# Splitting the last expert's down projection, output sum and store of the final chunk into smaller pieces

A Trainium2 kernel in raw Bass, reviewed for correctness before it was run.

## The reference

~~~python
import numpy as np
import jax
import jax.numpy as jnp
def _softmax(x, axis=-1):
    return jax.nn.softmax(x, axis=axis)
def _gelu(x):
    return jax.nn.gelu(x, approximate=True)
def _silu(x):
    return jax.nn.silu(x)
def _sigmoid(x):
    return jax.nn.sigmoid(x)
def _layernorm(x, axis=-1, eps=1e-05):
    m = jnp.mean(x, axis=axis, keepdims=True)
    v = jnp.var(x, axis=axis, keepdims=True)
    return (x - m) / jnp.sqrt(v + eps)
def _scatter_add(tgt, idx, src, axis=0):
    return tgt.at[idx].add(src)
def _segment_sum(src, seg, n):
    return jax.ops.segment_sum(src, seg, n)
kernel_name = 'mk_prb_d1_jaxref_r8_f050e0'
def setup_inputs(seed: int=0):
    np.random.seed(seed)
    _w = jnp.asarray
    def _L0_attn_setup():
        import jax, jax.numpy as jnp
        import numpy as np
        NUM_HEADS = 16
        EPS = 1e-12
        def _l2norm(t):
            n = jnp.sqrt(jnp.sum(t * t, axis=-1, keepdims=True))
            return t / jnp.maximum(n, EPS)
        key = jax.random.key(seed)
        kx, kq, kk, kv = jax.random.split(key, 4)
        B, S, E = (2, 256, 128)
        head_dim = E // NUM_HEADS
        bound = 1.0 / np.sqrt(E)
        x = jax.random.normal(kx, (B, S, E), dtype=jnp.float32)
        Wq = jax.random.uniform(kq, (E, E), dtype=jnp.float32, minval=-bound, maxval=bound)
        Wk = jax.random.uniform(kk, (E, E), dtype=jnp.float32, minval=-bound, maxval=bound)
        Wv = jax.random.uniform(kv, (E, E), dtype=jnp.float32, minval=-bound, maxval=bound)
        g_scale = jnp.asarray(np.sqrt(head_dim), dtype=jnp.float32)
        return {'x': x, 'Wq': Wq, 'Wk': Wk, 'Wv': Wv, 'g_scale': g_scale}
    _L0_attn_in = _L0_attn_setup()
    def _L0_ffn_setup():
        import jax, jax.numpy as jnp
        import numpy as np
        DIM = 128
        N_HEADS = 16
        N_KV_HEADS = 4
        HEAD_DIM = DIM // N_HEADS
        N_REP = N_HEADS // N_KV_HEADS
        N_EXPERTS = 4
        TOP_K = 2
        HIDDEN = 3 * DIM
        EPS = 1.1920928955078125e-07
        def _rmsnorm(x, g):
            var = jnp.mean(jnp.square(x), axis=-1, keepdims=True)
            return x * jax.lax.rsqrt(var + EPS) * g
        def _rotate_half(x):
            x1, x2 = jnp.split(x, 2, axis=-1)
            return jnp.concatenate([-x2, x1], axis=-1)
        def _rope_tables(S):
            inv_freq = 1.0 / 10000.0 ** (jnp.arange(0, HEAD_DIM, 2, dtype=jnp.float32) / HEAD_DIM)
            freqs = jnp.arange(S, dtype=jnp.float32)[:, None] * inv_freq[None, :]
            emb = jnp.concatenate([freqs, freqs], axis=-1)
            return (jnp.cos(emb), jnp.sin(emb))
        def _attention(x, wq, wk, wv, wo):
            B, S, D = x.shape
            q = (x @ wq).reshape(B, S, N_HEADS, HEAD_DIM).transpose(0, 2, 1, 3)
            k = (x @ wk).reshape(B, S, N_KV_HEADS, HEAD_DIM).transpose(0, 2, 1, 3)
            v = (x @ wv).reshape(B, S, N_KV_HEADS, HEAD_DIM).transpose(0, 2, 1, 3)
            cos, sin = _rope_tables(S)
            q = q * cos + _rotate_half(q) * sin
            k = k * cos + _rotate_half(k) * sin
            k = jnp.repeat(k, N_REP, axis=1)
            v = jnp.repeat(v, N_REP, axis=1)
            scores = jnp.einsum('bhqd,bhkd->bhqk', q, k) / jnp.sqrt(jnp.float32(HEAD_DIM))
            causal = jnp.tril(jnp.ones((S, S), dtype=bool))
            scores = jnp.where(causal, scores, -jnp.inf)
            attn = jax.nn.softmax(scores, axis=-1)
            out = jnp.einsum('bhqk,bhkd->bhqd', attn, v)
            return out.transpose(0, 2, 1, 3).reshape(B, S, D) @ wo
        def _moe(x, gate, w1, w2, w3):
            B, S, D = x.shape
            xf = x.reshape(-1, D)
            probs = jax.nn.softmax(xf @ gate, axis=-1)
            w, idx = jax.lax.top_k(probs, TOP_K)
            w = w / jnp.sum(w, axis=-1, keepdims=True)
            oh = jax.nn.one_hot(idx, N_EXPERTS, dtype=xf.dtype)
            comb = jnp.einsum('nk,nke->ne', w, oh)
            out = jnp.zeros_like(xf)
            for e in range(N_EXPERTS):
                h = jax.nn.silu(xf @ w1[e]) * (xf @ w3[e])
                out = out + comb[:, e:e + 1] * (h @ w2[e])
            return out.reshape(B, S, D)
        key = jax.random.key(seed)
        ks = jax.random.split(key, 12)
        s = 0.02
        B, S = (2, 256)
        return {'x': jax.random.normal(ks[0], (B, S, DIM), jnp.float32), 'g1': jnp.ones((DIM,), jnp.float32), 'g2': jnp.ones((DIM,), jnp.float32), 'wq': jax.random.normal(ks[1], (DIM, N_HEADS * HEAD_DIM), jnp.float32) * s, 'wk': jax.random.normal(ks[2], (DIM, N_KV_HEADS * HEAD_DIM), jnp.float32) * s, 'wv': jax.random.normal(ks[3], (DIM, N_KV_HEADS * HEAD_DIM), jnp.float32) * s, 'wo': jax.random.normal(ks[4], (N_HEADS * HEAD_DIM, DIM), jnp.float32) * s, 'gate': jax.random.normal(ks[5], (DIM, N_EXPERTS), jnp.float32) * s, 'w1': jax.random.normal(ks[6], (N_EXPERTS, DIM, HIDDEN), jnp.float32) * s, 'w2': jax.random.normal(ks[7], (N_EXPERTS, HIDDEN, DIM), jnp.float32) * s, 'w3': jax.random.normal(ks[8], (N_EXPERTS, DIM, HIDDEN), jnp.float32) * s}
    _L0_ffn_in = _L0_ffn_setup()
    _d = {'L0_attn_x': _L0_attn_in['x'], 'L0_attn_Wq': _L0_attn_in['Wq'], 'L0_attn_Wk': _L0_attn_in['Wk'], 'L0_attn_Wv': _L0_attn_in['Wv'], 'L0_attn_g_scale': _L0_attn_in['g_scale'], 'L0_ffn_g1': _L0_ffn_in['g1'], 'L0_ffn_g2': _L0_ffn_in['g2'], 'L0_ffn_wq': _L0_ffn_in['wq'], 'L0_ffn_wk': _L0_ffn_in['wk'], 'L0_ffn_wv': _L0_ffn_in['wv'], 'L0_ffn_wo': _L0_ffn_in['wo'], 'L0_ffn_gate': _L0_ffn_in['gate'], 'L0_ffn_w1': _L0_ffn_in['w1'], 'L0_ffn_w2': _L0_ffn_in['w2'], 'L0_ffn_w3': _L0_ffn_in['w3']}
    _x0 = _d['L0_attn_x']
    _d['L0_attn_x'] = jax.random.normal(jax.random.fold_in(jax.random.key(seed), 1), (2, 1024, 128), dtype=_x0.dtype)
    del _x0
    return _d
def reference(L0_attn_x, L0_attn_Wq, L0_attn_Wk, L0_attn_Wv, L0_attn_g_scale, L0_ffn_g1, L0_ffn_g2, L0_ffn_wq, L0_ffn_wk, L0_ffn_wv, L0_ffn_wo, L0_ffn_gate, L0_ffn_w1, L0_ffn_w2, L0_ffn_w3):
    def _L0_attn_ref(x, Wq, Wk, Wv, g_scale):
        import jax, jax.numpy as jnp
        import numpy as np
        NUM_HEADS = 16
        EPS = 1e-12
        def _l2norm(t):
            n = jnp.sqrt(jnp.sum(t * t, axis=-1, keepdims=True))
            return t / jnp.maximum(n, EPS)
        B, S, E = x.shape
        H = NUM_HEADS
        D = E // H
        q = (x @ Wq.T).reshape(B, S, H, D).transpose(0, 2, 1, 3)
        k = (x @ Wk.T).reshape(B, S, H, D).transpose(0, 2, 1, 3)
        v = (x @ Wv.T).reshape(B, S, H, D).transpose(0, 2, 1, 3)
        q = _l2norm(q)
        k = _l2norm(k)
        scores = g_scale * jnp.einsum('bhqd,bhkd->bhqk', q, k)
        attn = jax.nn.softmax(scores, axis=-1)
        out = jnp.einsum('bhqk,bhkd->bhqd', attn, v)
        out = out.transpose(0, 2, 1, 3).reshape(B, S, E)
        return out
    def _L0_ffn_ref(x, g1, g2, wq, wk, wv, wo, gate, w1, w2, w3):
        import jax, jax.numpy as jnp
        import numpy as np
        DIM = 128
        N_HEADS = 16
        N_KV_HEADS = 4
        HEAD_DIM = DIM // N_HEADS
        N_REP = N_HEADS // N_KV_HEADS
        N_EXPERTS = 4
        TOP_K = 2
        HIDDEN = 3 * DIM
        EPS = 1.1920928955078125e-07
        def _rmsnorm(x, g):
            var = jnp.mean(jnp.square(x), axis=-1, keepdims=True)
            return x * jax.lax.rsqrt(var + EPS) * g
        def _rotate_half(x):
            x1, x2 = jnp.split(x, 2, axis=-1)
            return jnp.concatenate([-x2, x1], axis=-1)
        def _rope_tables(S):
            inv_freq = 1.0 / 10000.0 ** (jnp.arange(0, HEAD_DIM, 2, dtype=jnp.float32) / HEAD_DIM)
            freqs = jnp.arange(S, dtype=jnp.float32)[:, None] * inv_freq[None, :]
            emb = jnp.concatenate([freqs, freqs], axis=-1)
            return (jnp.cos(emb), jnp.sin(emb))
        def _attention(x, wq, wk, wv, wo):
            B, S, D = x.shape
            q = (x @ wq).reshape(B, S, N_HEADS, HEAD_DIM).transpose(0, 2, 1, 3)
            k = (x @ wk).reshape(B, S, N_KV_HEADS, HEAD_DIM).transpose(0, 2, 1, 3)
            v = (x @ wv).reshape(B, S, N_KV_HEADS, HEAD_DIM).transpose(0, 2, 1, 3)
            cos, sin = _rope_tables(S)
            q = q * cos + _rotate_half(q) * sin
            k = k * cos + _rotate_half(k) * sin
            k = jnp.repeat(k, N_REP, axis=1)
            v = jnp.repeat(v, N_REP, axis=1)
            scores = jnp.einsum('bhqd,bhkd->bhqk', q, k) / jnp.sqrt(jnp.float32(HEAD_DIM))
            causal = jnp.tril(jnp.ones((S, S), dtype=bool))
            scores = jnp.where(causal, scores, -jnp.inf)
            attn = jax.nn.softmax(scores, axis=-1)
            out = jnp.einsum('bhqk,bhkd->bhqd', attn, v)
            return out.transpose(0, 2, 1, 3).reshape(B, S, D) @ wo
        def _moe(x, gate, w1, w2, w3):
            B, S, D = x.shape
            xf = x.reshape(-1, D)
            probs = jax.nn.softmax(xf @ gate, axis=-1)
            w, idx = jax.lax.top_k(probs, TOP_K)
            w = w / jnp.sum(w, axis=-1, keepdims=True)
            oh = jax.nn.one_hot(idx, N_EXPERTS, dtype=xf.dtype)
            comb = jnp.einsum('nk,nke->ne', w, oh)
            out = jnp.zeros_like(xf)
            for e in range(N_EXPERTS):
                h = jax.nn.silu(xf @ w1[e]) * (xf @ w3[e])
                out = out + comb[:, e:e + 1] * (h @ w2[e])
            return out.reshape(B, S, D)
        x = x + _attention(_rmsnorm(x, g1), wq, wk, wv, wo)
        x = x + _moe(_rmsnorm(x, g2), gate, w1, w2, w3)
        return x
    x = L0_attn_x
    xn = _layernorm(x, axis=-1)
    x = x + _L0_attn_ref(xn, L0_attn_Wq, L0_attn_Wk, L0_attn_Wv, L0_attn_g_scale) + _L0_ffn_ref(xn, L0_ffn_g1, L0_ffn_g2, L0_ffn_wq, L0_ffn_wk, L0_ffn_wv, L0_ffn_wo, L0_ffn_gate, L0_ffn_w1, L0_ffn_w2, L0_ffn_w3)
    return x
_drawn_inputs = setup_inputs
def setup_inputs(seed=0):
    import zlib
    import numpy as np
    out = dict(_drawn_inputs(seed))
    spreads = {'L0_ffn_g1': (1.0, 0.6), 'L0_ffn_g2': (1.0, 0.6)}
    factors = {'L0_ffn_wq': 8.0,
     'L0_ffn_wk': 8.0,
     'L0_ffn_wv': 8.0,
     'L0_ffn_wo': 8.0,
     'L0_ffn_gate': 8.0,
     'L0_ffn_w1': 8.0,
     'L0_ffn_w2': 8.0,
     'L0_ffn_w3': 8.0,
     'L0_attn_Wq': 8.0,
     'L0_attn_Wk': 8.0,
     'L0_attn_Wv': 8.0}
    for name, (base, spread) in spreads.items():
        noise = np.random.default_rng([zlib.crc32(name.encode()), seed]).standard_normal(out[name].shape)
        drawn = base * np.exp(spread * noise) if base else spread * noise
        out[name] = jnp.asarray(drawn.astype(out[name].dtype))
    for name, factor in factors.items():
        out[name] = (out[name] * factor).astype(out[name].dtype)
    return out
~~~

## The kernel before

This version passed the check below.

Parts that the change does not touch are left out, as marked.

~~~python
from contextlib import ExitStack
import concourse.bass as bass
from concourse import mybir
F32 = mybir.dt.float32
F32R = mybir.dt.float32r
ALU = mybir.AluOpType
ACT = mybir.ActivationFunctionType
AX = mybir.AxisListType
P = 128
BATCH, SEQ, DIM = 2, 1024, 128
TILES = BATCH * SEQ // P
SEQ_TILES = SEQ // P
CT = 4
CHUNKS = TILES // CT
CHUNK = CT * P
HEADS, KV_HEADS, HD = 16, 4, 8
GROUP = 4
GROUPS = HEADS // GROUP
ITERS = BATCH * GROUPS
EXPERTS, HIDDEN = 4, 384
HT = HIDDEN // P
QK_HEADS = 2 * HEADS
ROPE_HEADS = HEADS + KV_HEADS
GROUP_ROPE = GROUP + 1
QK_COLS, ROPE_COLS, V_COLS = 2 * DIM, ROPE_HEADS * HD, DIM + KV_HEADS * HD
LN_EPS, RMS_EPS, NORM_EPS = 1e-5, 1.1920928955078125e-07, 1e-12
COS_BOUND = 64.0
MASKED = -1e30
BIG = 3e38
BANK = 512
HALVES = 2
HALF_COLS = HALVES * HD
PRODUCT_ROWS = 4 * HD
MAX_ROWS = PRODUCT_ROWS + 1
SHIFT_ROW = PRODUCT_ROWS + 1
SCORE_ROWS = 64
HEAD_ROWS = 64
COS_GROUP_COLS = GROUP * HALF_COLS
ROPE_GROUP_COLS = GROUP_ROPE * HALF_COLS
PAIRS = ((0, 1), (2, 3))
ALL = (0, 1, 2, 3)
COS, CAUSAL = 0, 1
ALL_STEPS = [(COS, half, j, pair, half * BANK, BANK) for half in range(2) for j in range(SEQ_TILES) for pair in PAIRS]
COS_STEPS = len(ALL_STEPS)
# ... lines 45 to 49 left out
STEPS = len(ALL_STEPS)
UNITS, UNIT_OF_STEP, LAST_STEP = [], [], []
# ... lines 52 to 58 left out
UNITS_AN_ITERATION = len(UNITS)
COS_UNITS = sum(u[0] == COS for u in UNITS)
MASKS = SEQ_TILES
PROB_SLOTS = 4
EARLY_WARM_UP, BETWEEN_CHUNKS, WARM_UP = 28, 6, 6
LAST_OF_HALF = [n for n, u in enumerate(UNITS) if n + 1 == len(UNITS) or UNITS[n + 1][:2] != u[:2]]
# ... lines 65 to 80 left out
UNIT_STEP = unit_steps(ITERS)
UNITS_AT = {}
for _n, _step in enumerate(UNIT_STEP):
    UNITS_AT.setdefault(_step, []).append(_n)
END = UNIT_STEP[-1] + 1
MAX_FILLS = [((4, 0, 512, False),), ((5, 0, 512, False),), ((6, 0, 512, False),), ((7, 0, 512, False),),
             ((0, 0, 128, True), (2, 0, 384, True)), ((1, 0, 256, True), (5, 512, 256, True)), ((3, 0, 512, True),),
             ((4, 512, 128, True), (6, 512, 384, True)), ((7, 512, 512, True),)]
MAX_JOBS = [(pair, fill) for fill in range(len(MAX_FILLS)) for pair in range(2)]
EARLY = 10
FIRST_JOBS = [("rope", 0, 0), ("rope", 0, 1)]
EARLY_STEPS = (30, 32, 34, 35, 41, 42, 46, 48, 49, 51)
MAX_STEPS = (8, 10, 12, 14, 16, 18, 19, 22)
FIRST_MAX_STEPS = (4, 5, 7, 8, 10, 11, 13, 14, 16, 17, 19, 20, 21, 22, 23, 25, 26, 27)
# ... lines 95 to 112 left out
JOBS = [(-1, 0, job) for job in FIRST_JOBS]
# ... lines 114 to 116 left out
JOBS_AT = {}
for _n, (_step, _place, _job) in enumerate(JOBS):
    JOBS_AT.setdefault((_step, _place), []).append(_n)
SLOTS = ((0, 1), (2, 3))
AUX_BANKS = (5, 6, 7)
SLOT, STEP_READ = [], []
FIRST_FILL, FILL_BANK, FILL_READ = [], [], []
# ... lines 124 to 148 left out
FILLS = len(FILL_BANK)
JOB_OF = {job: n for n, (step, place, job) in enumerate(JOBS)}
# ... lines 151 to 153 left out
WEIGHT_STEPS = 21
LAID = {"cos": 16 * 5 * GROUP, "rope": 16 * (2 * GROUP + 6), "neg_max": 16 * GROUP}
def build(nc, x, wq_cos, wk_cos, wv_cos, g_scale, g1, g2, wq, wk, wv, wo, gate, w1, w2, w3,
          cos_table, sin_table, out):
    ctx = ExitStack()
    with ctx:
        def sb(name, shape, dt=F32):
            return ctx.enter_context(nc.sbuf_tensor(name, shape, dt))
        def sem(name):
            return ctx.enter_context(nc.semaphore(name))
# ... lines 164 to 175 left out
        mask_q = sb("mask_q", [P, BANK])
        stat = sb("stat", [P, TILES, 6])
        s_mean, s_diff, s_var = sb("s_mean", [P, TILES]), sb("s_diff", [P, TILES]), sb("s_var", [P, TILES])
        roots = sb("roots", [P, 2, TILES])
        scales = sb("scales", [P, 2, TILES])
        parts_cos = sb("parts_cos", [P, TILES * QK_HEADS * HALF_COLS])
        parts_rope = sb("parts_rope", [P, TILES * ROPE_HEADS * HALF_COLS])
        v_cos = sb("v_cos", [P, TILES * DIM])
        v_causal = sb("v_causal", [P, TILES * KV_HEADS * HD])
        q_cos_t = [sb(f"q_cos_t{i}", [P, 2, SEQ]) for i in range(2)]
        k_cos_t = [sb(f"k_cos_t{i}", [P, 2, SEQ]) for i in range(2)]
# ... lines 187 to 199 left out
        att_cos = sb("att_cos", [P, SEQ_TILES, GROUP * HD])
        att_causal = sb("att_causal", [P, TILES, DIM])
        probs = sb("probs", [P, PROB_SLOTS, GROUP, BANK])
        masked_scores = sb("masked_scores", [P, 2, BANK], mybir.dt.bfloat16)
        w_1 = parts_cos[:, 0:EXPERTS * HIDDEN].rearrange("p (e h) -> p e h", e=EXPERTS)
        w_3 = parts_cos[:, EXPERTS * HIDDEN:2 * EXPERTS * HIDDEN].rearrange("p (e h) -> p e h", e=EXPERTS)
        w_2 = parts_rope[:, 0:EXPERTS * HIDDEN].rearrange("p (e d) -> p e d", d=DIM)
        room = probs[:, :, :, :].rearrange("p a h s -> p (a h s)")
        def part(start, size):
# ... lines 209 to 218 left out
        att_t = [parts_rope[:, EXPERTS * HIDDEN + i * CHUNK:EXPERTS * HIDDEN + (i + 1) * CHUNK] for i in range(2)]
        xf_t = part(0, TILES * P)
        hidden = [part(2048 + 1536 * i, HT * CHUNK).rearrange("p (h n) -> p h n", h=HT) for i in range(2)]
        gated = [part(5120 + 512 * i, CHUNK) for i in range(2)]
        logits_of_batch = [part(6144 + 512 * b, CHUNK) for b in range(BATCH)]
        sum_sq = s_mean
        logits = sb("logits", [P, TILES, EXPERTS])
        g_exp, g_rank = sb("g_exp", [P, TILES, EXPERTS]), sb("g_rank", [P, TILES, EXPERTS])
        g_cmp = sb("g_cmp", [P, 6, TILES])
        comb = sb("comb", [P, TILES * EXPERTS])
        neg_abs_g = sb("neg_abs_g", [P, 1])
        cos_shift, shift_parts, shift_rows = sb("cos_shift", [P, 1]), sb("shift_parts", [P, 2]), sb("shift_rows", [P, 2])
        unused = sb("unused", [P, 9])
        ps = ctx.enter_context(nc.psum_tensor("ps", [P, 8, BANK], F32))
# ... lines 233 to 235 left out
        def slot(n):
            return ps[:, SLOTS[SLOT[n]][0]:SLOTS[SLOT[n]][0] + 2, :]
        x_landed = [sem(f"x_landed{i}") for i in range(CHUNKS)]
        wqkv_landed = sem("wqkv_landed")
        small_landed = sem("small_landed")
# ... lines 241 to 270 left out
        first_rows_in_psum = sem("first_rows_in_psum")
        first_rows_copied = sem("first_rows_copied")
        other_rows_copied = sem("other_rows_copied")
        choices_made = sem("choices_made")
        scores_ready = sem("scores_ready")
        probs_ready = sem("probs_ready")
        masked_zeroed = sem("masked_zeroed")
        value_units_done = sem("value_units_done")
        sums_copied = sem("sums_copied")
        aux_filled = sem("aux_filled")
        aux_read = sem("aux_read")
        neg_max_steps = sem("neg_max_steps")
        recips_ready = sem("recips_ready")
        rope_laid = [sem(f"rope_laid{i}") for i in range(2)]
        cos_laid = [sem(f"cos_laid{i}") for i in range(2)]
        neg_max_laid = sem("neg_max_laid")
        v_cos_padded = sem("v_cos_padded")
        v_causal_padded = sem("v_causal_padded")
        ffn_in_done = {n: sem("ffn_in_" + n) for n in (
            "transposed", "copied", "projected", "residual", "squares", "squares_summed", "cos_added", "all_added")}
        gating_done = {n: sem("gating_" + n) for n in (
            "mean_squares", "rms", "rms_inverse", "normalised", "transposed", "copied", "products", "logits_copied",
            "logits_transposed", "weight_steps", "logit_exps")}
        experts_done = {n: sem("experts_" + n) for n in (
            "up_products", "silus", "hidden", "down_products", "outputs_summed", "stored")}
        block = ctx.enter_context(nc.Block())
        def step_scores(n):
            kind, half, j, heads, q0, width = ALL_STEPS[n % STEPS]
            if len(heads) == 2:
                return slot(n)[:, :, 0:width]
            return slot(n)[:, :, 0:2 * width].rearrange("p i (a n) -> p i a n", a=2)
        def unit_probs(unit):
            return probs[:, unit % PROB_SLOTS, :, :]
        def step_probs(n):
            it, step = divmod(n, STEPS)
            kind, half, j, heads, q0, width = ALL_STEPS[step]
            lo = q0 - half * BANK
            to = unit_probs(it * UNITS_AN_ITERATION + UNIT_OF_STEP[step])
            if len(heads) == 2:
                return to[:, heads[0]:heads[0] + 2, lo:lo + width]
            return to[:, :, lo:lo + width].rearrange("p (a i) n -> p i a n", i=2)
        def halves_of(c):
            width_cos, width_rope = CT * QK_HEADS * HALF_COLS, CT * ROPE_HEADS * HALF_COLS
            return [flat[:, c * width:(c + 1) * width].rearrange("p (h s d) -> p s h d", s=HALVES, d=HD)
                    for flat, width in ((parts_cos, width_cos), (parts_rope, width_rope))]
        def cos_parts_of(it, a, t):
            at = ((it // GROUPS * SEQ_TILES + a * CT + t) * GROUPS + it % GROUPS) * 2 * COS_GROUP_COLS
            return parts_cos[:, at:at + 2 * COS_GROUP_COLS]
        def first_rows(i, half):
# ... lines 320 to 324 left out
        def _(sp):
            for c in range(CHUNKS):
                b, t0 = divmod(c * CT, SEQ_TILES)
                src = x[b, t0 * P:(t0 + CT) * P, :].rearrange("(t p) d -> p t d", p=P)
                dst = x_tok[:, c * CHUNK:(c + 1) * CHUNK].rearrange("p (t d) -> p t d", t=CT)
                sp.dma_start(dst, src).then_inc(x_landed[c], 16)
            sp.dma_start(g1_col[:, :], g1).then_inc(small_landed, 16)
            sp.dma_start(g2_col[:, :], g2).then_inc(small_landed, 16)
            sp.dma_start(g_col[:, :], g_scale).then_inc(small_landed, 16)
            sp.dma_start(cos_t[:, :], cos_table).then_inc(tables_landed, 16)
            sp.dma_start(sin_t[:, :], sin_table).then_inc(tables_landed, 16)
            sp.dma_start(w_o[:, :], wo).then_inc(rest_landed, 16)
            sp.dma_start(w_gate[:, 0:EXPERTS], gate).then_inc(rest_landed, 16)
            def copy_rows(signal, to, row, of, first, rows):
                sp.dma_start(to[row:row + rows, :], of[first:first + rows, :]).then_inc(signal, 16)
            def lay_out_queries(signal, to, of):
                for h in range(GROUP):
# ... lines 342 to 348 left out
            def lay_out_cos(it):
                sp.wait_ge(aux_read, fills_through("cos", it, 1))
                if it >= 2:
                    sp.wait_ge(scores_ready, (it - 2) * STEPS + COS_STEPS)
                signal = cos_laid[it % 2]
                if it == 1:
                    sp.wait_ge(rows_cleared, 6)
                for h in range(GROUP):
                    first = h % 2 * HEAD_ROWS
# ... lines 358 to 362 left out
            def lay_out_rope(it):
                sp.wait_ge(aux_read, fills_through("rope", it, 1))
                if it >= 2:
                    sp.wait_ge(scores_ready, (it - 1) * STEPS)
                if it < 2:
                    sp.wait_ge(rows_cleared, 2 * it + 2)
                for i in range(2):
                    lay_out_key(rope_laid[it % 2], k_causal_t[it % 2], i * HEAD_ROWS, parts_t["rope"], COS_GROUP_COLS)
                lay_out_queries(rope_laid[it % 2], q_causal_t[it % 2], parts_t["rope"])
            lay_out_rope(0)
            for it in range(ITERS):
                if it < ITERS - 1:
                    lay_out_rope(it + 1)
                if it == GROUPS:
                    sp.dma_start(w_1, w1.rearrange("e i h -> i e h")).then_inc(expert_weights_landed, 16)
                    sp.dma_start(w_3, w3.rearrange("e i h -> i e h")).then_inc(expert_weights_landed, 16)
                    sp.dma_start(w_2, w2.rearrange("e (h i) d -> i (e h) d", i=P)).then_inc(expert_weights_landed, 16)
                sp.wait_ge(aux_read, fills_through("neg_max", it, 0))
                for h in range(GROUP):
                    row = (h % 2) * HEAD_ROWS + SHIFT_ROW
                    sp.dma_start(q_causal_t[it % 2][row:row + 2, h // 2, :], neg_max_t[16 * h:16 * h + 16, :])\
                      .then_inc(neg_max_laid, 16)
                if it < ITERS - 1:
                    lay_out_cos(it + 1)
            for c in range(CHUNKS):
                b, t0 = divmod(c * CT, SEQ_TILES)
                dst = out[b, t0 * P:(t0 + CT) * P, :].rearrange("(t p) d -> p t d", p=P)
                sp.wait_ge(experts_done["outputs_summed"], (c + 1) * EXPERTS + 2)
                sp.dma_start(dst, x_tok[:, c * CHUNK:(c + 1) * CHUNK].rearrange("p (t d) -> p t d", t=CT))\
                  .then_inc(experts_done["stored"], 16)
            sp.wait_ge(experts_done["stored"], 16 * CHUNKS)
        @block.gpsimd
        def _(pool):
            pool.memset(ident[:, :], 0.0).then_inc(constants_made, 1)
            pool.memset(mask_q[:, :], 0.0).then_inc(constants_made, 1)
            pool.wait_ge(constants_made, 2)
            pool.affine_select(out=ident[:, :], in_=ident[:, :], compare_op=ALU.not_equal, fill=1.0,
                               base=0, pattern=[[-1, P]], channel_multiplier=1).then_inc(constants_made, 1)
            diagonal = mask_q[:, BANK - P:BANK]
            pool.affine_select(out=diagonal, in_=diagonal, compare_op=ALU.is_ge, fill=MASKED,
                               base=0, pattern=[[-1, P]], channel_multiplier=1).then_inc(constants_made, 1)
            pool.memset(v_cos_pad[:, :, :, HD:], 0.0).then_inc(buffers_cleared, 1)
            pool.memset(v_causal_pad[0][:, :, HD:], 0.0).then_inc(buffers_cleared, 1)
            pool.memset(v_causal_pad[1][:, :, HD:], 0.0).then_inc(buffers_cleared, 1)
            pool.memset(neg_piece[:, :, :, :], BIG).then_inc(buffers_cleared, 1)
            pool.memset(neg_max_parts[:, :], 0.0).then_inc(buffers_cleared, 1)
            pool.memset(w_gate[:, EXPERTS:], 0.0).then_inc(buffers_cleared, 1)
            pool.wait_ge(buffers_cleared, 6)
            pool.memset(v_cos_pad[:, :, :, HD:HD + 1], 1.0).then_inc(buffers_cleared, 1)
            pool.memset(v_causal_pad[0][:, :, HD:HD + 1], 1.0).then_inc(buffers_cleared, 1)
            pool.memset(v_causal_pad[1][:, :, HD:HD + 1], 1.0).then_inc(buffers_cleared, 1)
            pool.wait_ge(buffers_cleared, 9)
            def clear_rows(i):
                pool.memset(q_causal_t[i][:, :, :], 0.0).then_inc(rows_cleared, 1)
                pool.memset(k_causal_t[i][:, :], 1.0).then_inc(rows_cleared, 1)
# ... lines 418 to 468 left out
            def pad_cos_values(it):
# ... lines 470 to 472 left out
                for t in range(SEQ_TILES):
                    at = (b * SEQ_TILES + t) * DIM + g * GROUP * HD
                    one = v_cos[:, at:at + GROUP * HD].rearrange("p (h d) -> p h d", h=GROUP)
                    ins = pool.tensor_copy(v_cos_pad[:, t, :, 0:HD], one)
                ins.then_inc(v_cos_padded, 1)
            for c in range(CHUNKS):
                rotate(c)
            pool.wait_ge(v_copied, 2)
# ... lines 481 to 488 left out
            for it in range(ITERS):
# ... lines 490 to 499 left out
                pool.wait_ge(aux_read, fills_through("out", it, 1))
                x_heads = x_tok[:, :].rearrange("p (t d) -> p t d", d=DIM)[
                    :, b * SEQ_TILES:(b + 1) * SEQ_TILES, g * GROUP * HD:(g + 1) * GROUP * HD]
                pool.tensor_tensor(x_heads, x_heads, att_cos[:, :, :], ALU.add).then_inc(ffn_in_done["cos_added"], 1)
            pool.wait_ge(ffn_in_done["cos_added"], ITERS)
            for c in range(CHUNKS):
                chunk = slice(c * CHUNK, (c + 1) * CHUNK)
                if c < 2:
                    pool.wait_ge(aux_read, fills_through("wo", ITERS - 1, c))
                else:
                    pool.wait_ge(ffn_in_done["residual"], c - 1)
                pool.tensor_tensor(x_tok[:, chunk], x_tok[:, chunk], xn[:, chunk], ALU.add)\
                   .then_inc(ffn_in_done["all_added"], 1)
        @block.scalar
        def _(act):
            rope_q, rope_k = slice(0, GROUP * HD), slice(GROUP * HD, GROUP_ROPE * HD)
            cos_columns = w_qk[:, 0:QK_COLS].rearrange("p (g w c) -> p g w c", g=GROUPS, w=2)
            for dst, src in ((cos_columns[:, :, 0, :], wq_cos), (cos_columns[:, :, 1, :], wk_cos),
                             (rope_columns(rope_q), wq), (rope_columns(rope_k), wk)):
                act.dma_start(dst, src.rearrange("i (g c) -> i g c", g=GROUPS)).then_inc(wqkv_landed, 16)
            for dst, src in ((w_v[:, 0:128], wv_cos), (w_v[:, 128:160], wv)):
                act.dma_start(dst, src).then_inc(wqkv_landed, 16)
            act.wait_ge(stats_made, 1)
            act.wait_ge(constants_made, 4)
# ... lines 524 to 531 left out
            def copy_projections(c):
# ... lines 533 to 541 left out
                act.activation(v_cos[:, c * CHUNK:(c + 1) * CHUNK].rearrange("p (b t n) -> p b t n", b=2, t=2),
                               v_ps[:, :, :, 0:DIM], ACT.Copy).then_inc(v_copied, 1)
                act.wait_ge(q_and_k_copied, c + 1)
                act.wait_ge(norm_squares_ready, c)
# ... lines 546 to 577 left out
            for n in range(ITERS * STEPS):
# ... lines 579 to 582 left out
                if n == len(PAIRS):
                    act.wait_ge(cos_halves, CHUNKS - 1)
                    act.wait_ge(rope_steps, 4 * (CHUNKS - 1))
                elif n == 2 * len(PAIRS):
                    act.wait_ge(cos_halves, CHUNKS)
                    act.wait_ge(rope_halves, CHUNKS - 1)
                elif n == 3 * len(PAIRS):
                    act.wait_ge(rope_halves, CHUNKS)
                act.wait_ge(scores_ready, n + 1)
                act.activation(step_probs(n), step_scores(n), ACT.Exp).then_inc(probs_ready, 1)
# ... lines 593 to 620 left out
            for c in range(CHUNKS):
                for k in range(EXPERTS * HT):
# ... lines 623 to 626 left out
                    if c == 0 and k == 9:
                        load_table(7, ACT.Sqrt)
                        root_mean_squares(1)
                        load_table(8, ACT.Silu)
                    act.wait_ge(experts_done["up_products"], c * (EXPERTS * HT) + (k + 1))
                    act.wait_ge(experts_done["hidden"], c * (EXPERTS * HT) + (k + 1))
                    act.activation(gated[k % 2], ps[:, k % 2, :], ACT.Silu).then_inc(experts_done["silus"], 1)
                    if c == 1 and k == 0:
                        copy_xf(2)
# ... lines 636 to 639 left out
        def _(dve):
# ... lines 641 to 862 left out
            normalise_units(0)
            for c in range(1, CHUNKS):
                read_projections(c)
                write_second_cos_halves(c - 1)
                write_second_rope_halves(c - 1)
                normalise_units(c)
                if c == 2:
                    for n in range(len(FIRST_JOBS)):
                        empty_banks(n)
            write_second_cos_halves(CHUNKS - 1)
            write_second_rope_halves(CHUNKS - 1)
            dve.wait_ge(choices_made, 14)
            for i in range(4):
# ... lines 876 to 904 left out
            def subtract_greatest(b):
                dve.wait_ge(gating_done["logits_transposed"], b + 1)
                logits_ps = ps[:, 6, :].rearrange("p (t c n) -> p c t n", t=CT, c=CHUNKS)[:, 2 * b:2 * b + 2, :, 0:EXPERTS]
                g_max = g_cmp[:, 0, tiles_of(b)]
                link2(dve.tensor_reduce(g_max.rearrange(by_chunk, c=2), logits_ps, AX.X, ALU.max))
# ... lines 910 to 914 left out
            def compare(b):
# ... lines 916 to 919 left out
                link2(ins)
            def rank(b, first, last):
                for n, (i, j) in list(enumerate(pairs))[first:last]:
                    beats = g_cmp[:, n, tiles_of(b)]
                    link2(dve.tensor_tensor(g_rank[:, tiles_of(b), j], g_rank[:, tiles_of(b), j], beats, ALU.add))
# ... lines 925 to 940 left out
                elif k == 3:
                    compare(b)
                    rank(b, 0, 2)
                elif k == 4:
                    rank(b, 2, 6)
                elif k == 5:
                    weigh(b)
            def second_batch_part(k):
                if k == 1:
                    add_attention(2)
                    add_attention(3)
                elif k in (6, 7):
                    dve.wait_ge(ffn_in_done["residual"], k - 5)
                    if k == 6:
                        dve.wait_ge(gating_done["transposed"], 2)
                    sum_squares(k - 4)
                    if k == 7:
                        mean_squares(1)
                elif k == 9:
                    invert_rms(1)
                    normalise_f(2)
                elif k == 10:
                    normalise_f(3)
            def add_expert(c, e):
                dve.wait_ge(experts_done["down_products"], c * EXPERTS + (e + 3))
                if e == 0:
                    dve.wait_ge(ffn_in_done["all_added"], c + 1)
                if e:
                    dve.wait_ge(experts_done["outputs_summed"], c * EXPERTS + (e + 2))
                for t in range(CT):
                    acc_t = x_tok[:, c * CHUNK + t * DIM:c * CHUNK + (t + 1) * DIM]
                    at = (c * CT + t) * EXPERTS + e
                    ins = dve.scalar_tensor_tensor(
                        out=acc_t, in0=ps[:, 4 + e % 2, t * DIM:(t + 1) * DIM], scalar=comb[:, at:at + 1], in1=acc_t,
                        op0=ALU.mult, op1=ALU.add)
                ins.then_inc(experts_done["outputs_summed"], 1)
            for c in range(CHUNKS):
                for e in range(EXPERTS):
                    for h in range(HT):
                        k = e * HT + h
                        dve.wait_ge(experts_done["silus"], c * (EXPERTS * HT) + (k + 1))
                        if h == 0:
                            dve.wait_ge(experts_done["down_products"], c * EXPERTS + (e + 1))
                        dve.tensor_tensor(hidden[e % 2][:, h, :], gated[k % 2], ps[:, 2 + k % 2, :], ALU.mult)\
                           .then_inc(experts_done["hidden"], 1)
                        if c < BATCH:
                            weight_part(c, k)
                        if c == 0:
                            second_batch_part(k)
                    if e:
                        add_expert(c, e - 1)
                add_expert(c, EXPERTS - 1)
        @block.tensor
        def _(pe):
            pe.wait_ge(constants_made, 4)
            def warm_up(products, wait_bank):
                for _ in range(products):
                    pe.matmul(ps[:, wait_bank, 0:P], ident[:, :], ident[:, :], start=True, stop=True)
            def transpose_xn(c):
                pe.wait_ge(xn_made, CT * c + CT)
                if c >= 2:
                    pe.wait_ge(xt_ready, c - 1)
                for t in range(CT):
                    at = (c * CT + t) * DIM
                    ins = pe.transpose(ps[:, 6 + c % 2, t * P:(t + 1) * P], xn[:, at:at + DIM], ident[:, :])
                ins.then_inc(xt_in_psum, 1)
            def project_chunk(c):
# ... lines 1008 to 1011 left out
                for t in range(CT):
                    pe.matmul(ps[:, t, 0:QK_COLS + ROPE_COLS], xn_t[c % 2][:, t * P:(t + 1) * P], w_qk[:, :],
                              start=True, stop=True)
                pe.wait_ge(v_read, c)
                for t in range(CT):
                    v_out = ps[:, 4 + t // 2, (t % 2) * V_COLS:(t % 2 + 1) * V_COLS]
                    ins = pe.matmul(v_out, xn_t[c % 2][:, t * P:(t + 1) * P], w_v[:, :], start=True, stop=True)
                ins.then_inc(projected, 1)
            def fill_banks(n):
# ... lines 1021 to 1030 left out
                if kind == "max":
# ... lines 1032 to 1035 left out
                    for t, key, keys, diagonal in MAX_FILLS[fill]:
                        at += keys
                        for i in range(2):
                            rows = slice(i * HEAD_ROWS, i * HEAD_ROWS + MAX_ROWS)
                            ins = pe.matmul(aux(m + i)[:, at - keys:at],
                                            rounded(q_causal_t[it % 2][rows, pair, t * P:(t + 1) * P]),
                                            rounded(k_causal_t[it % 2][rows, key:key + keys]),
                                            start=True, stop=True, skip_group_check=True)
                            if (t, key) == MAX_FILLS[fill][-1][:2]:
                                ins.then_inc(aux_filled, 1)
# ... lines 1046 to 1066 left out
                elif kind == "wo":
                    for t in range(CT):
                        ins = pe.matmul(aux(m)[:, t * DIM:(t + 1) * DIM], att_t[a][:, t * P:(t + 1) * P], w_o[:, :],
                                        start=True, stop=True)
                elif kind == "neg_max":
                    ins = pe.transpose(aux(m)[:, 0:P], neg_max_parts[:, :], ident[:, :])
# ... lines 1073 to 1077 left out
            def score_step(n):
# ... lines 1079 to 1094 left out
                for h in heads:
# ... lines 1096 to 1103 left out
                    ins = pe.matmul(slot(n)[:, i, at:at + width], rounded(keys[:, j * P:(j + 1) * P]),
                                    rounded(queries[:, q0:q0 + width]), start=True, stop=True, skip_group_check=True)
                ins.then_inc(scores_ready, 1)
            def value_unit(n):
                it, u = divmod(n, UNITS_AN_ITERATION)
                kind, half, j = UNITS[u]
                pe.wait_ge(probs_ready, it * STEPS + LAST_STEP[u] + 1)
# ... lines 1111 to 1118 left out
                for h in range(GROUP):
                    v = v_causal_pad[it % 2][:, j, :] if kind == CAUSAL else v_cos_pad[:, j, h, :]
                    ins = pe.matmul(acc[32 * h:32 * h + 32, lo:], v, unit_probs(n)[:, h, lo:],
                                    start=j == 0, stop=True, skip_group_check=True)
                ins.then_inc(value_units_done, 1)
            warm_up(EARLY_WARM_UP, 5)
            transpose_xn(0)
            transpose_xn(1)
            pe.wait_ge(weights_scaled, 3)
            for c in range(CHUNKS):
                project_chunk(c)
                if c + 2 < CHUNKS:
                    transpose_xn(c + 2)
            pe.wait_ge(rope_halves, 2)
# ... lines 1133 to 1140 left out
            pe.wait_ge(choices_made, 14)
            pe.wait_ge(v_read, CHUNKS)
            pe.wait_ge(first_parts_copied, 2)
            for half in range(2):
                for i in range(4):
                    if half:
                        pe.wait_ge(first_rows_copied, i + 1)
                    pe.matmul(ps[:, 4 + i, :], rounded(choose[:, i, :]),
                              rounded(parts_t["cos"][:, half * BANK:(half + 1) * BANK]), start=True, stop=True)\
                      .then_inc(first_rows_in_psum, 1)
            pe.wait_ge(q_and_k_copied, CHUNKS)
            pe.wait_ge(rope_input_ready, CHUNKS)
            warm_up(WARM_UP, 3)
            pe.wait_ge(rope_input_ready, CHUNKS)
            pe.wait_ge(buffers_cleared, 9)
            for n in range(END + 1):
# ... lines 1157 to 1168 left out
            def project_out(c):
                pe.wait_ge(ffn_in_done["copied"], c - 1)
                for t in range(CT):
                    ins = pe.matmul(ps[:, 3 + c, t * DIM:(t + 1) * DIM], att_t[c % 2][:, t * P:(t + 1) * P],
                                    w_o[:, :], start=True, stop=True)
                ins.then_inc(ffn_in_done["projected"], 1)
            def transpose_f(c):
                pe.wait_ge(gating_done["normalised"], c + 1)
                bank = c if c < 2 else 4 + c
                for t in range(CT):
                    ins = pe.transpose(ps[:, bank, t * P:(t + 1) * P], f_stage[c % 2][:, t * DIM:(t + 1) * DIM], ident[:, :])
                ins.then_inc(gating_done["transposed"], 1)
            def up(c, k):
                e, h = divmod(k, HT)
                tokens = xf_t[:, c * CHUNK:(c + 1) * CHUNK]
                pe.wait_ge(experts_done["hidden"], c * (EXPERTS * HT) + k + 1)
                pe.matmul(ps[:, k % 2, :], w_1[:, e, h * P:(h + 1) * P], tokens, start=True, stop=True)
                pe.matmul(ps[:, 2 + k % 2, :], w_3[:, e, h * P:(h + 1) * P], tokens, start=True, stop=True)\
                  .then_inc(experts_done["up_products"], 1)
            def gate(c):
                pe.wait_ge(gating_done["copied"], c // 2 * 2 + 2)
                pe.matmul(ps[32 * c:32 * c + 32, 7, :], w_gate[:, :], xf_t[:, c * CHUNK:(c + 1) * CHUNK],
                          start=True, stop=True, skip_group_check=True).then_inc(gating_done["products"], 1)
            def down(c, e):
                pe.wait_ge(experts_done["hidden"], c * (EXPERTS * HT) + ((e + 1) * HT + 2))
                pe.wait_ge(experts_done["outputs_summed"], c * EXPERTS + (e + 1))
                for t in range(CT):
                    for h in range(HT):
                        ins = pe.matmul(ps[:, 4 + e % 2, t * DIM:(t + 1) * DIM],
                                        hidden[e % 2][:, h, t * P:(t + 1) * P], w_2[:, e * HT + h, :],
                                        start=h == 0, stop=h == HT - 1)
                ins.then_inc(experts_done["down_products"], 1)
            def transpose_logits(b):
                pe.wait_ge(gating_done["logits_copied"], b + 1)
                for t in range(CT):
                    ins = pe.transpose(ps[:, 6, t * P:(t + 1) * P], logits_of_batch[b][:, t * P:(t + 1) * P], ident[:, :])
                ins.then_inc(gating_done["logits_transposed"], 1)
            pe.wait_ge(probs_ready, ITERS * STEPS)
            transpose_f(0)
            pe.wait_ge(sums_copied, 4 * ITERS)
            transpose_attention(2)
            pe.wait_ge(aux_read, FILLS)
            transpose_attention(3)
            transpose_f(1)
            pe.wait_ge(expert_weights_landed, 48)
            pe.wait_ge(gating_done["copied"], 1)
            up(0, 0)
            pe.wait_ge(gating_done["copied"], 2)
            for c in range(CHUNKS):
                if c == 1:
                    pe.wait_ge(gating_done["weight_steps"], 2)
                    transpose_f(2)
                    transpose_f(3)
                for k in range(1, EXPERTS * HT):
                    up(c, k)
                    if c == 0 and k == 1:
                        project_out(2)
                        project_out(3)
                    if c < BATCH and k == 2:
                        gate(2 * c)
                        gate(2 * c + 1)
                    if c < BATCH and k == 3:
                        if c == 0:
                            pe.wait_ge(ffn_in_done["residual"], 2)
                        transpose_logits(c)
                    if k % HT == 0:
                        down(c, k // HT - 1)
                if c < CHUNKS - 1:
                    up(c + 1, 0)
                down(c, EXPERTS - 1)
def kernel(**inputs):
    import numpy as _np
    import concourse.bacc as _bacc
    from concourse import mybir as _mybir
    from concourse.bass_utils import run_bass_kernel_spmd as _run
    inv_freq = _np.float32(1.0) / _np.float32(10000.0) ** (_np.arange(0, HD, 2, dtype=_np.float32) / _np.float32(HD))
    freqs = _np.arange(SEQ, dtype=_np.float32)[:, None] * inv_freq.astype(_np.float32)[None, :]
    angles = _np.concatenate([freqs, freqs], axis=-1)
    sign = _np.where(_np.arange(HD) < HD // 2, -1.0, 1.0)
    def tiled(table):
        table = table.astype(_np.float32).reshape(SEQ_TILES, P, HD)
        return _np.ascontiguousarray(table.transpose(1, 0, 2).reshape(P, SEQ_TILES * HD))
    given = {name.replace("L0_", ""): _np.asarray(a) for name, a in inputs.items()}
    arrays = {
        "x": given["attn_x"], "wq_cos": given["attn_Wq"].T, "wk_cos": given["attn_Wk"].T, "wv_cos": given["attn_Wv"].T,
        "g_scale": _np.broadcast_to(given["attn_g_scale"].reshape(1, 1), (P, 1)),
        "g1": given["ffn_g1"].reshape(P, 1), "g2": given["ffn_g2"].reshape(P, 1),
        "wq": given["ffn_wq"], "wk": given["ffn_wk"], "wv": given["ffn_wv"], "wo": given["ffn_wo"],
        "gate": given["ffn_gate"], "w1": given["ffn_w1"], "w2": given["ffn_w2"], "w3": given["ffn_w3"],
        "cos_table": tiled(_np.cos(angles)), "sin_table": tiled(_np.sin(angles) * sign),
    }
    nc = _bacc.Bacc("TRN2", target_bir_lowering=False, num_devices=1)
    feeds, aps = {}, {}
    for name, a in arrays.items():
        feeds[f"in_{name}"] = _np.ascontiguousarray(a)
        aps[name] = nc.dram_tensor(f"in_{name}", a.shape, _mybir.dt.float32, kind="ExternalInput").ap()
    result = nc.dram_tensor("out_dram", (BATCH, SEQ, DIM), _mybir.dt.float32, kind="ExternalOutput").ap()
# ... lines 1266 to 1268 left out
~~~

## The change

The change shortens the tail of the kernel. For the last chunk and last expert, `last_down` starts the down products as soon as each 128-row block of `hidden` exists, instead of waiting for all three. Each token tile is signalled on its own through `last_tiles`, so the vector engine can add a tile while the tensor engine finishes the next ones. The final chunk is then stored in two halves under `last_tiles_summed`, so the first store overlaps the remaining sums.

~~~diff
--- before.py
+++ after.py
@@ -291,9 +291,10 @@
         gating_done = {n: sem("gating_" + n) for n in (
             "mean_squares", "rms", "rms_inverse", "normalised", "transposed", "copied", "products", "logits_copied",
             "logits_transposed", "weight_steps", "logit_exps")}
         experts_done = {n: sem("experts_" + n) for n in (
-            "up_products", "silus", "hidden", "down_products", "outputs_summed", "stored")}
+            "up_products", "silus", "hidden", "down_products", "outputs_summed", "last_tiles",
+            "last_tiles_summed", "stored")}
         block = ctx.enter_context(nc.Block())
         def step_scores(n):
             kind, half, j, heads, q0, width = ALL_STEPS[n % STEPS]
             if len(heads) == 2:
@@ -383,15 +384,21 @@
                     sp.dma_start(q_causal_t[it % 2][row:row + 2, h // 2, :], neg_max_t[16 * h:16 * h + 16, :])\
                       .then_inc(neg_max_laid, 16)
                 if it < ITERS - 1:
                     lay_out_cos(it + 1)
-            for c in range(CHUNKS):
+            for c in range(CHUNKS - 1):
                 b, t0 = divmod(c * CT, SEQ_TILES)
                 dst = out[b, t0 * P:(t0 + CT) * P, :].rearrange("(t p) d -> p t d", p=P)
                 sp.wait_ge(experts_done["outputs_summed"], (c + 1) * EXPERTS + 2)
                 sp.dma_start(dst, x_tok[:, c * CHUNK:(c + 1) * CHUNK].rearrange("p (t d) -> p t d", t=CT))\
                   .then_inc(experts_done["stored"], 16)
-            sp.wait_ge(experts_done["stored"], 16 * CHUNKS)
+            for t in range(TILES - CT, TILES, 2):
+                b, t0 = divmod(t, SEQ_TILES)
+                dst = out[b, t0 * P:(t0 + 2) * P, :].rearrange("(t p) d -> p t d", p=P)
+                sp.wait_ge(experts_done["last_tiles_summed"], t + 2 - (TILES - CT))
+                sp.dma_start(dst, x_tok[:, t * DIM:(t + 2) * DIM].rearrange("p (t d) -> p t d", t=2))\
+                  .then_inc(experts_done["stored"], 16)
+            sp.wait_ge(experts_done["stored"], 16 * (CHUNKS + 1))
         @block.gpsimd
         def _(pool):
             pool.memset(ident[:, :], 0.0).then_inc(constants_made, 1)
             pool.memset(mask_q[:, :], 0.0).then_inc(constants_made, 1)
@@ -961,20 +968,27 @@
                     normalise_f(2)
                 elif k == 10:
                     normalise_f(3)
             def add_expert(c, e):
-                dve.wait_ge(experts_done["down_products"], c * EXPERTS + (e + 3))
+                last = (c, e) == (CHUNKS - 1, EXPERTS - 1)
+                if not last:
+                    dve.wait_ge(experts_done["down_products"], c * EXPERTS + (e + 3))
                 if e == 0:
                     dve.wait_ge(ffn_in_done["all_added"], c + 1)
                 if e:
                     dve.wait_ge(experts_done["outputs_summed"], c * EXPERTS + (e + 2))
                 for t in range(CT):
                     acc_t = x_tok[:, c * CHUNK + t * DIM:c * CHUNK + (t + 1) * DIM]
                     at = (c * CT + t) * EXPERTS + e
+                    if last:
+                        dve.wait_ge(experts_done["last_tiles"], t + 1)
                     ins = dve.scalar_tensor_tensor(
                         out=acc_t, in0=ps[:, 4 + e % 2, t * DIM:(t + 1) * DIM], scalar=comb[:, at:at + 1], in1=acc_t,
                         op0=ALU.mult, op1=ALU.add)
-                ins.then_inc(experts_done["outputs_summed"], 1)
+                    if last:
+                        ins.then_inc(experts_done["last_tiles_summed"], 1)
+                if not last:
+                    ins.then_inc(experts_done["outputs_summed"], 1)
             for c in range(CHUNKS):
                 for e in range(EXPERTS):
                     for h in range(HT):
                         k = e * HT + h
@@ -1197,8 +1211,19 @@
                         ins = pe.matmul(ps[:, 4 + e % 2, t * DIM:(t + 1) * DIM],
                                         hidden[e % 2][:, h, t * P:(t + 1) * P], w_2[:, e * HT + h, :],
                                         start=h == 0, stop=h == HT - 1)
                 ins.then_inc(experts_done["down_products"], 1)
+            def last_down():
+                c, e = CHUNKS - 1, EXPERTS - 1
+                pe.wait_ge(experts_done["outputs_summed"], c * EXPERTS + (e + 1))
+                for h in range(HT):
+                    pe.wait_ge(experts_done["hidden"], c * (EXPERTS * HT) + (e * HT + h + 3))
+                    for t in range(CT):
+                        ins = pe.matmul(ps[:, 4 + e % 2, t * DIM:(t + 1) * DIM],
+                                        hidden[e % 2][:, h, t * P:(t + 1) * P], w_2[:, e * HT + h, :],
+                                        start=h == 0, stop=h == HT - 1, skip_group_check=True)
+                        if h == HT - 1:
+                            ins.then_inc(experts_done["last_tiles"], 1)
             def transpose_logits(b):
                 pe.wait_ge(gating_done["logits_copied"], b + 1)
                 for t in range(CT):
                     ins = pe.transpose(ps[:, 6, t * P:(t + 1) * P], logits_of_batch[b][:, t * P:(t + 1) * P], ident[:, :])
@@ -1234,9 +1259,10 @@
                     if k % HT == 0:
                         down(c, k // HT - 1)
                 if c < CHUNKS - 1:
                     up(c + 1, 0)
-                down(c, EXPERTS - 1)
+                    down(c, EXPERTS - 1)
+            last_down()
 def kernel(**inputs):
     import numpy as _np
     import concourse.bacc as _bacc
     from concourse import mybir as _mybir
~~~

## The check

The check is the build for the chip, then a run in the instruction-level simulator with its race detector on. The run must end, and the outputs must be finite and agree with the reference within bounds. The ways it can end:

A. it passes
B. a data race: two accesses to the same memory (SBUF, PSUM or DRAM) that nothing orders, a PSUM bank conflict among them
C. a semaphore race: a wait that different increments can meet, or an increment or clear that is not ordered with a wait and can change what the wait sees
D. deadlock or hang: instructions wait on each other for ever, whether the build finds the cycle, the simulator stops, or the run times out
E. NaN or inf turns up in an output or on the way
F. wrong values: finite, but they differ from the reference by more than the check allows
G. a read of memory that was never written or still holds another tile's data, or an access out of bounds
H. the build refuses the kernel: no space, an operand or instruction that the hardware rules do not allow, or a check of the builder such as low-precision accumulation
I. the chip stops the program with an error

## The review, before the run

**Least trusted place: PSUM bank 5 in `last_down` and `add_expert(3, 3)`.** With e = 3, `ps[:, 4 + e % 2, ...]` is bank 5 for all four tiles. A tile is 128 fp32 columns, so the four tiles fill one 2 KiB bank.

**Bank 5, PE writes against DVE reads.**
- In the old `down`, one increment followed all twelve matmuls, so no read of the bank met a write.
- Now the h = 2 matmul of tile 0 increments `last_tiles` to 1. The DVE passes `dve.wait_ge(experts_done["last_tiles"], t + 1)` and reads columns 0:128.
- The PE goes straight on to h = 2 of tiles 1, 2 and 3, writing columns 128:512 of the same bank on all 128 partitions.
- No semaphore orders the read of tile 0 with the write of tile 1. The same holds for tiles 1 and 2 against the later writes.
- The bytes are disjoint. The Trainium skill's page "PSUM — Partial Sum Buffer" says that disjoint columns of one bank and quadrant still collide, and that the guard must be by bank.
- The rest of the visible kernel keeps that discipline. `up` alternates whole banks, and a `max` fill increments only after its last matmul. `pe.wait_ge(rope_input_ready, CHUNKS)` stands before `warm_up(WARM_UP, 3)`, although that warm-up writes only columns 0:128 of bank 3.

**Bank 5, accumulation.**
- The loop is now h outside and t inside, with `start=h == 0` for every t. Four groups are therefore open in one bank.
- By the same page, each start clears the written-bits of the whole bank. After the h = 0 row, only columns 384:512 keep theirs.
- At h = 1, tiles 0, 1 and 2 find clear bits and overwrite. At h = 2 they accumulate.
- Tiles 0 to 2 thus lose the h = 0 third of `h @ w2[3]`, and tile 3 is right. `skip_group_check=True` silences the check that would object.
- Expert 3 is among the top two for roughly half the tokens, and `w1`, `w2` and `w3` are scaled by 8. The error would be far above rounding. This is a second, independent fault, visible only if the run reaches the comparison.

**Counts checked and found safe.**
- `hidden`: the existing waits imply a base of 2. `last_down` waits for 36 + 9 + h + 3 = 48, 49, 50, which are products 46, 47 and 48 of 48. The block h is ready each time.
- `outputs_summed`: `last_down` waits for 16, which is base 2 plus 14 sums. That includes expert 1 of chunk 3, the previous reader of bank 5. `add_expert(3, 3)` waits for 17, and 17 is now the final count.
- `down_products`: it ends at 17. The largest remaining wait is `add_expert(3, 2)` at 12 + 2 + 3 = 17.
- The reuse wait for `hidden[1]` in chunk 3 is 16, which is also reached.
- `last_tiles`: the PE makes four increments in order, against waits 1 to 4.
- `last_tiles_summed`: the DVE makes four increments. SP waits for 2 at t = 12 and 4 at t = 14.
- `stored`: three chunk stores and two half stores give 5 × 16 = 80, which equals `16 * (CHUNKS + 1)`. Stores 0 to 2 wait for 6, 10 and 14.
- No cycle: PE waits on earlier DVE work, DVE waits on PE tiles, and SP waits on DVE.

**Other points checked.**
- Placement: `down(c, EXPERTS - 1)` is now inside `if c < CHUNKS - 1`, so the last product is issued once. `down(3, 2)` still runs at k = 9.
- Store indices: t = 12 and 14 give b = 1 with t0 = 4 and 6. Both sides are [128, 2, 128] and together cover the old range.
- `x_tok`: each half store waits for the sums of its own two tiles. The later DVE writes touch other columns.
- `hidden[1]` is not written again after product 48.
- Operand dtypes, the operand shapes of the matmuls and sums, and SBUF allocation are unchanged. Nothing unwritten is read, and values stay finite.

Both faults are real. The bank conflict arises while the run is still executing, before outputs are compared, so it should be reported first if the detector works by bank. If the detector works only by bytes, the lost partial sums give wrong values.

A 3%, B 58%, C 1%, D 1%, E 1%, F 33%, G 1%, H 1%, I 1%.

Forecast: B

## The result

The version failed with a data race.

~~~text
PsumBankConflict: PSUM bank conflict (core 0): DVE READ(ps) and the earlier PE WRITE(ps) both use PSUM bank 5, partitions 0-31, and nothing orders them: the earlier instruction is PE instruction #2896 and engine DVE is only synchronized with PE instructions through #2893. Two engines may not access one 2048-byte PSUM bank within the same 32-partition quadrant at the same time, reads included and whether or not their bytes overlap (here partitions 0-127 on PE and 0-127 on DVE): the bank is one single-ported RAM per partition and the hardware does not arbitrate. On trn2 the NEFF runs to completion and NRT reports TRAINIUM_NC_ERROR_TYPE_PSUM_COLLISION (NRT_EXEC_COMPLETED_WITH_ERR, code 1004), a colliding read can return corrupted data and a colliding Activation or DVE write is mostly dropped; measured for every pairing of a PE write, an Activation read or write and a DVE read or write in one block, clean across quadrants and across banks. Order the two with a semaphore wait, or put them on different banks. (neuron-cc's scheduler fences such pairs, in a pass concourse does not run; Tile serializes the accesses to each PSUM bank.)
Prior Instruction I-7925 :  PE Matmult out=[dt.float32@ps_set+2944:[[4096, 128], [1, 128]]] in=[dt.float32@parts_rope_set+1408:[[5120, 128], [1, 128]], dt.float32@probs_set+4992:[[8192, 128], [1, 128]]] start_tensor_calc=False stop_tensor_calc=True tile_size=(128, 128) tile_position=(0, 0)  update:S[experts_last_tiles]++1
Current Instruction I-3848 : DVE TensorScalarPtr wait:S[experts_last_tiles]>=1 out=[dt.float32@x_tok_set+1536:[[2048, 128], [1, 128]]] in=[dt.float32@ps_set+2560:[[4096, 128], [1, 128]], dt.float32@comb_set+51:[[64, 128], [1, 1]], dt.float32@x_tok_set+1536:[[2048, 128], [1, 128]]] op0=AluOpType.mult reverse0=False op1=AluOpType.add reverse1=False apply_transpose=False is_tensor_scalar_addr=False is_scalar_tensor_tensor=True is_tensor_tensor_scan=False negate_second_output=False  update:S[experts_last_tiles_summed]++1
~~~

## The repair

A later version passed the same check. Against the failing version:

~~~diff
--- before.py
+++ after.py
@@ -215,18 +215,19 @@
         rope_in_of_chunk = [part(start, CT * ROPE_COLS) for start in (3328, 6144)]
         rope_a_of_chunk = [part(start, CT * ROPE_COLS) for start in (5120, 6784)]
         rope_b = part(7424, CT * ROPE_COLS)
         f_stage = [parts_cos[:, 2 * EXPERTS * HIDDEN + i * CHUNK:2 * EXPERTS * HIDDEN + (i + 1) * CHUNK] for i in range(2)]
         att_t = [parts_rope[:, EXPERTS * HIDDEN + i * CHUNK:EXPERTS * HIDDEN + (i + 1) * CHUNK] for i in range(2)]
         xf_t = part(0, TILES * P)
         hidden = [part(2048 + 1536 * i, HT * CHUNK).rearrange("p (h n) -> p h n", h=HT) for i in range(2)]
         gated = [part(5120 + 512 * i, CHUNK) for i in range(2)]
         logits_of_batch = [part(6144 + 512 * b, CHUNK) for b in range(BATCH)]
+        last_banks = (5, 6, 7, 0)
         sum_sq = s_mean
         logits = sb("logits", [P, TILES, EXPERTS])
         g_exp, g_rank = sb("g_exp", [P, TILES, EXPERTS]), sb("g_rank", [P, TILES, EXPERTS])
         g_cmp = sb("g_cmp", [P, 6, TILES])
         comb = sb("comb", [P, TILES * EXPERTS])
         neg_abs_g = sb("neg_abs_g", [P, 1])
         cos_shift, shift_parts, shift_rows = sb("cos_shift", [P, 1]), sb("shift_parts", [P, 2]), sb("shift_rows", [P, 2])
         unused = sb("unused", [P, 9])
         ps = ctx.enter_context(nc.psum_tensor("ps", [P, 8, BANK], F32))
@@ -975,20 +976,21 @@
                 if e == 0:
                     dve.wait_ge(ffn_in_done["all_added"], c + 1)
                 if e:
                     dve.wait_ge(experts_done["outputs_summed"], c * EXPERTS + (e + 2))
                 for t in range(CT):
                     acc_t = x_tok[:, c * CHUNK + t * DIM:c * CHUNK + (t + 1) * DIM]
                     at = (c * CT + t) * EXPERTS + e
                     if last:
                         dve.wait_ge(experts_done["last_tiles"], t + 1)
+                    bank = last_banks[t] if last else 4 + e % 2
                     ins = dve.scalar_tensor_tensor(
-                        out=acc_t, in0=ps[:, 4 + e % 2, t * DIM:(t + 1) * DIM], scalar=comb[:, at:at + 1], in1=acc_t,
+                        out=acc_t, in0=ps[:, bank, t * DIM:(t + 1) * DIM], scalar=comb[:, at:at + 1], in1=acc_t,
                         op0=ALU.mult, op1=ALU.add)
                     if last:
                         ins.then_inc(experts_done["last_tiles_summed"], 1)
                 if not last:
                     ins.then_inc(experts_done["outputs_summed"], 1)
             for c in range(CHUNKS):
                 for e in range(EXPERTS):
                     for h in range(HT):
                         k = e * HT + h
@@ -1210,21 +1212,21 @@
                     for h in range(HT):
                         ins = pe.matmul(ps[:, 4 + e % 2, t * DIM:(t + 1) * DIM],
                                         hidden[e % 2][:, h, t * P:(t + 1) * P], w_2[:, e * HT + h, :],
                                         start=h == 0, stop=h == HT - 1)
                 ins.then_inc(experts_done["down_products"], 1)
             def last_down():
                 c, e = CHUNKS - 1, EXPERTS - 1
                 pe.wait_ge(experts_done["outputs_summed"], c * EXPERTS + (e + 1))
                 for h in range(HT):
-                    pe.wait_ge(experts_done["hidden"], c * (EXPERTS * HT) + (e * HT + h + 3))
+                    pe.wait_ge(experts_done["hidden"], c * (EXPERTS * HT) + (e * HT + max(h, 1) + 3))
                     for t in range(CT):
-                        ins = pe.matmul(ps[:, 4 + e % 2, t * DIM:(t + 1) * DIM],
+                        ins = pe.matmul(ps[:, last_banks[t], t * DIM:(t + 1) * DIM],
                                         hidden[e % 2][:, h, t * P:(t + 1) * P], w_2[:, e * HT + h, :],
                                         start=h == 0, stop=h == HT - 1, skip_group_check=True)
                         if h == HT - 1:
                             ins.then_inc(experts_done["last_tiles"], 1)
             def transpose_logits(b):
                 pe.wait_ge(gating_done["logits_copied"], b + 1)
                 for t in range(CT):
                     ins = pe.transpose(ps[:, 6, t * P:(t + 1) * P], logits_of_batch[b][:, t * P:(t + 1) * P], ident[:, :])
                 ins.then_inc(gating_done["logits_transposed"], 1)
~~~

## Which parts matter

Each of these was run through the same check:

- only the part of the repair at lines 224 to 224 (from `sum_sq = s_mean`) of the failing version: failed with a data race, as before
- the repair without its part at lines 984 to 985 (from `ins = dve.scalar_tensor_tensor(`) of the failing version: gave wrong values ("output 0 (2, 1024, 128): relative error 2.812e-01 (under 2e-2 is asked for); farthest at (1, 931, 88): 58.370811462402344 for -54.575191497802734")
- the repair without its part at lines 1219 to 1221 (from `pe.wait_ge(experts_done["hidden"], c * (EXPERTS * HT) + (e * HT + h + `) of the failing version: failed with a data race, as before

## Why

**The lines.** In `last_down`, every output goes to `ps[:, 4 + e % 2, t * DIM:(t + 1) * DIM]`. With e = 3 that is bank 5 for all four tiles. The increment of `last_tiles` follows each h = 2 matmul, so the DVE may begin on one tile while the PE still writes the next tile into the same bank.

**The message, decoded.**
- The PE write is at `ps_set+2944` = 5 × 512 + 384: bank 5, t = 3. Its weight operand `parts_rope_set+1408` is block 11 = 3 × 3 + 2, so h = 2. `start_tensor_calc=False` and `stop_tensor_calc=True` fit that.
- The DVE read is at `ps_set+2560` = 5 × 512: bank 5, t = 0. `x_tok_set+1536` = 3 × 512 and `comb_set+51` = 12 × 4 + 3 confirm chunk 3, expert 3, tile 0.
- The DVE waited for `S[experts_last_tiles]>=1`. That covers the PE only through its first increment, which fits #2893. The h = 2 matmuls of tiles 1, 2 and 3 follow, which fits #2896 as tile 3.
- The bytes are disjoint, but the bank and the partitions are the same, and nothing orders the two accesses.

**What the repair does.** `last_banks = (5, 6, 7, 0)` gives each tile its own bank. The PE writes `ps[:, last_banks[t], ...]`, and the DVE reads `bank = last_banks[t] if last else 4 + e % 2`. When `last_tiles` reaches t + 1, the last write to tile t's bank is done. This cures the race and does not merely quiet the check.

**What the part runs decide.**
- The tuple alone changes no access, and the race stays.
- Without the PE hunk (lines 1219 to 1221), the PE still writes only bank 5, and the race stays.
- Without the DVE hunk, the race is gone but values are wrong. The DVE takes tiles 1 to 3 from bank 5, which in those columns still holds older down products. The farthest element, (1, 931, 88), lies in sequence tile 931 // 128 = 7, which is tile 3 of the last chunk.

So the two bank changes must come together, with the tuple they share.

**The changed wait.** `max(h, 1)` turns the `hidden` waits 48, 49, 50 into 49, 49, 50. The reason can be read in the code. Bank 0 holds the first product of `up(3, 10)`, since k % 2 = 0. The scalar engine reads it in its `Silu`, and the DVE waits for that before it makes `hidden` product 47. A `hidden` count of 49 is base 2 plus 47, so it proves bank 0 has been read. With 48, the h = 0 matmul of tile 3 could overwrite bank 0 under that read. No run isolates this wait, because the part that was removed also contained the bank change. A version with the new banks and the old wait was not run.

**A second fault.** In the failing version, h is the outer loop and four `start=h == 0` groups are open in bank 5. Under the PSUM rule that a start clears the written-bits of the whole bank, the h = 1 matmuls of tiles 0 to 2 would overwrite their h = 0 parts. The separate banks remove this as well. The run stopped at the race, so no run shows the wrong sums. Making the DVE wait for all four tiles would order the bank accesses but leave this fault (not run).

**No part in the failure.** The split stores, the `stored` count and the `last_tiles_summed` waits are unchanged in the version that passed.

## On a chip

Yes. The tool message and the Trainium skill's page "PSUM — Partial Sum Buffer" both say that a PE write and a DVE read that overlap in time on one bank and quadrant raise `PSUM_COLLISION` (status 1004) and can return wrong data, even on disjoint columns; whether they overlap in a given execute is a matter of timing. By the same page, the four starts in one bank would also lose partial sums on the chip with no error.

## The review in hindsight

The review named the race and chose the right letter. The deciding step was to place all four tiles by number ("bank 5 for all four tiles"), then ask what the PE does after the increment: "The PE goes straight on to h = 2 of tiles 1, 2 and 3". It then judged the guard by bank rather than by byte, which is the rule the tool applied.

Its semaphore counts hold, and the repair leaves most of them untouched. It also found the cleared written-bits. That second fault follows from the documented rule, but "Both faults are real" is firmer than the runs allow, since none reached a comparison with that fault alone.

One claim has no support in the text: "`skip_group_check=True` silences the check that would object". Nothing shown says what that flag checks, and the repair keeps the flag with one group per bank.

## What to carry to other kernels

When one completion signal is split into per-tile signals so that a consumer can start early, check whether any later write of the producer that nothing orders with the early read lies in the same PSUM bank and quadrant. Disjoint columns do not help. If tiles are moved to separate banks, change the writing and the reading side together. When a reduction loop is moved outside the tile loop, also check that no two accumulation groups are open in one bank and quadrant with a start on each. When a bank is borrowed for this, find the last access to it by every other engine and make the wait count cover those accesses.
